# A change to a kernel

A Trainium2 kernel in raw Bass. Each change is traced through the code before it is run; then its result is given, and at the end why.

## The inputs

From the reference program:

~~~python
kernel_name = 'mk_adj_resnorm_d4_adj_r2_d7a6da'
~~~

The reference program's inputs, by name, type and shape:

~~~text
x: float32 [128, 64, 256]
adj: float32 [128, 64, 64]
nodemask: bool [128, 64]
L0_gnn_W_qkv: float32 [256, 1536]
L0_gnn_W_out: float32 [512, 256]
L0_gnn_b_out: float32 [256]
L1_gnn_W: float32 [256, 512]
L2_gnn_W1: float32 [512, 256]
L2_gnn_b1: float32 [512]
L2_gnn_gamma: float32 [512]
L2_gnn_beta: float32 [512]
L2_gnn_W2: float32 [256, 512]
L2_gnn_b2: float32 [256]
L3_gnn_Wqk: float32 [256, 256]
L3_gnn_bqk: float32 [256]
L3_gnn_Wl: float32 [256, 256]
L3_gnn_bl: float32 [256]
L3_gnn_Wr: float32 [256, 256]
L3_gnn_Wd: float32 [256, 1]
L3_gnn_bd: float32 [256]
~~~

## The kernel

This version passes the check below. Parts that the changes do not touch are left out, as marked.

~~~python
from contextlib import ExitStack
import concourse.bass as bass
from concourse import mybir
ALU = mybir.AluOpType
ACT = mybir.ActivationFunctionType
AX = mybir.AxisListType
F32 = mybir.dt.float32
F32R = mybir.dt.float32r
BF16 = mybir.dt.bfloat16
U8 = mybir.dt.uint8
P = 128
N = 64
D = 256
B = 128
H = 8
DH = 64
HID = 512
T = 4
GRP = B * N // (T * P)
TOK = T * P
C = D // P
HP = H // 2
HC = HID // P
NBIAS = HID + 3 * D
EPS_LN = 1e-5
MIX = 0.33
BIG = 2.0 ** 120
SCHEDULE = [
# ... lines 29 to 44 left out
FILLS = {"graph_a": ["ht"], "graph_b": ["cnt"], "graph_c": ["sym"], "graph_m": ["meanT"], "graph_d": ["gT"],
# ... lines 46 to 48 left out
BANK = {}
PER_BANK = [0] * 8
# ... lines 51 to 62 left out
BEFORE = {}
# ... lines 64 to 66 left out
READ_OUT = {
# ... lines 68 to 73 left out
PER = {
# ... lines 75 to 85 left out
    "spread_hi": 2, "spread_lo": 2, "relu_ready": 4, "stats_h": 4, "mv_h": 4, "var_h": 4, "rstd_h": 4, "h_ready": 4,
    "hT_hi": 4, "hT_lo": 4, "down_ready": 2,
    "sum2_ready": 2, "stats2": 4, "mv2": 4, "var2": 2, "rstd2": 2, "x3_ready": 2,
    "z_ready": 2, "gate_ready": 2, "xg_ready": 2, "turn3_hi": 2, "turn3_lo": 2, "qk_tanh": 2, "qk_hi": 2,
    "qk_lo": 2,
    "sim_ready": 1, "simsum": 1, "simeps": 1, "simrec": 1, "s_ready": 1, "sT_ready": 1, "agg3_hi": 2, "agg3_lo": 2,
    "sum3_ready": 2, "stats3": 4, "mv3": 4, "var3": 2, "rstd3": 2, "x4_ready": 2,
}
def graph_layers(nc, x, x_t, adj, adj_row0, mask_rows, wqkv, w_out, b_out, w_mean_t, w1_t, b1, gamma_c, beta_c, w2_t, b2,
                 wqk_t, bqk_c, wl_t, bl, wr_t, wd_r, bd_r, ident_c, ones3_c, mrow_c, out):
    with ExitStack() as ctx:
        def sb(name, shape, dt=F32):
            return ctx.enter_context(nc.sbuf_tensor(name, shape, dt))
        def split(name, shape):
            return [sb(name + "_hi", shape, F32R), sb(name + "_lo", shape, F32R)]
        def part(pair, *at):
            return [p[at] for p in pair]
        wq = split("wq", [P, C, H * DH])
        wk = split("wk", [P, C, H * DH])
        wv = split("wv", [P, C, H * DH])
        wo = split("wo", [P, HP, D])
        wm = split("wm", [P, 2 * C, D])
        w1 = split("w1", [P, C, HID])
        w2 = split("w2", [P, HC, D])
        wqk = split("wqk", [P, C, D])
        wlr = split("wlr", [P, 2 * C, D])
# ... lines 112 to 117 left out
        bout = sb("bout", [P, D])
        wd = sb("wd", [P, D])
        bd = sb("bd", [P, D])
        gam = sb("gam", [P, HC])
        bet = sb("bet", [P, HC])
        bqk = sb("bqk", [P, C])
# ... lines 124 to 139 left out
        prob = sb("prob", [P, T, HP, 2, N])
# ... lines 141 to 144 left out
        pT = sb("pT", [P, 2, HP, P])
# ... lines 146 to 151 left out
        meanA = sb("meanA", [P, T, P])
        meanT = sb("meanT", [P, T, P])
        hT0 = sb("hT0", [P, T, P])
        bhT = sb("bhT", [P, T, P])
# ... lines 156 to 164 left out
        hT = split("hT", [P, HC, TOK])
        x1T = part(hT, slice(None), slice(0, C))
        aggT = part(hT, slice(None), slice(C, 2 * C))
        qkT = x1T
        agg3 = aggT
        spT = split("spT", [P, C, TOK])
        xgT = spT
        r = sb("r", [P, T, HID])
        qkraw = r[:, 0:C, :]
        yw = sb("yw", [P, T, D])
        gate = r[:, C:2 * C, :].rearrange("p a (b d) -> p (a b) d", d=D)
        xg = yw
# ... lines 177 to 187 left out
        rstd = [sb(f"rstd{i}", [P, T]) for i in range(5)]
        def lent(ap, n, m):
            return ap.rearrange("p (c n) -> p c n", n=m)[:, 0:n, :]
        def flat(ap):
            return ap.rearrange("p t n -> p (t n)")
        probf = prob[:, :, :, :, :].rearrange("p t h e n -> p (t h e n)")
        raw_q, raw_k, raw_v = r[:, 0:2, :], r[:, 2:4, :], lent(flat(xl[1][:, :, :]), C, HID)
        raw_o, raw_m, raw_1 = xl[2][:, :, :], yw[:, :, :], lent(flat(xl[0][:, :, :]), C, HID)
        raw_2 = lent(probf[:, 0:HC * D], HC, D)
        raw_lr = lent(pT[:, :, :, :].rearrange("p t a n -> p (t a n)"), HC, D)
        raw_qk = lent(flat(hT0[:, :, :]), C, D)
        biasrow = probf[0:1, HC * D:HC * D + HID + 2 * D]
        trow = flat(meanT[0:1, :, :])[:, 0:D]
        rem = [flat(gmat[0:1, :, :]), flat(gT[0:1, :, :])]
        bank = [ctx.enter_context(nc.psum_tensor(f"bank{i}", [P, 512], F32)) for i in range(8)]
        SEM = {n: ctx.enter_context(nc.semaphore(n)) for n in PER}
        full = [ctx.enter_context(nc.semaphore(f"bank{i}_full")) for i in range(8)]
        weights_in = ctx.enter_context(nc.semaphore("weights_in"))
        qkv_in = ctx.enter_context(nc.semaphore("qkv_in"))
        bias_in = ctx.enter_context(nc.semaphore("bias_in"))
        t_full = ctx.enter_context(nc.semaphore("t_full"))
        t_ready = ctx.enter_context(nc.semaphore("t_ready"))
        bias_ready = ctx.enter_context(nc.semaphore("bias_ready"))
        weights_ready = ctx.enter_context(nc.semaphore("weights_ready"))
        early_in = ctx.enter_context(nc.semaphore("early_in"))
        zero_ready = ctx.enter_context(nc.semaphore("zero_ready"))
        parted = ctx.enter_context(nc.semaphore("parted"))
        setup_dve = ctx.enter_context(nc.semaphore("setup_dve"))
        def count(sem, g, k, back=0):
            n = g * PER[sem] + (k - back * PER[sem])
            return (zero_ready, 4) if isinstance(n, int) and n <= 0 else (SEM[sem], n)
        def apart(eng, g):
            if not isinstance(g, int):
                eng.sem_inc(parted, 1)
        def unit(k):
            return prob[:, k - k % 2:k - k % 2 + 2, :, k % 2, :]
        def rows_of(ap):
            return ap.rearrange("p t h n -> p (t h) n")
        def bank_of(fill, i):
            return bank[BANK[(fill, i)][0]]
        def filled(fill, i, g, back=0):
            b, c = BANK[(fill, i)]
            n = g * PER_BANK[b] + (c + 1 - back * PER_BANK[b])
            return (zero_ready, 4) if isinstance(n, int) and n <= 0 else (full[b], n)
        def emptied(fill, i, g):
            b, (f, j), back = BEFORE[(fill, i)]
            if f in ("s_even", "s_odd"):
                return count("shift_ready", g, 2 * j + 1 + (f == "s_odd"), back)
            return count(READ_OUT[f], g, j + 1, back)
        def now_full(ins, fill, i):
            ins.then_inc(full[BANK[(fill, i)][0]], 1)
# ... lines 239 to 247 left out
        def run(steps, n, a, b, c):
            group = {"N": n, "A": a, "B": b, "C": c}
            for stream, name, i in SCHEDULE:
                if group[stream] is not None and name in steps:
                    steps[name](group[stream], i)
# ... lines 253 to 260 left out
        def _(sp):
            sp.dma_start(mcst[:, :], mrow_c).then_inc(early_in, 16)
            sp.dma_start(ident[:, :], ident_c).then_inc(early_in, 16)
            sp.dma_start(onesf[:, :], ones3_c).then_inc(early_in, 16)
            wqkv_v = wqkv.rearrange("(c k) (h i d) -> i c k h d", k=P, h=H, i=3)
            def load(n, a, b):
                if n is not None:
                    sp.wait_ge(*count("xT_lo", n, 2, 1))
                    for c in range(C):
                        sp.dma_start(xTin[:, c, :], xT_g[n][:, c, :]).then_inc(SEM["xT_in"], 16)
                if a is not None:
                    sp.wait_ge(*count("mask_rows", a, 2, 1))
                    apart(sp, a)
                    sp.dma_start(masks[:, :], mask_g[a]).then_inc(SEM["mask_in"], 16)
                    sp.wait_ge(*count("mix_sum", a, 1, 1))
                    sp.dma_start(adjA[:, :, :], adj_g[a]).then_inc(SEM["adjA_in"], 16)
                    sp.wait_ge(*count("sum0_ready", a, 2, 1))
                    sp.dma_start(xin[:, :, :], x_g[a]).then_inc(SEM["x_in"], 16)
                if b is not None:
                    sp.wait_ge(*count("meanA_ready", b, 1, 1))
                    sp.wait_ge(*count("sim_ready", b, 1, 1))
                    if isinstance(b, int) and b == 0:
                        sp.wait_ge(zero_ready, 1)
                    for h in range(2):
                        sp.dma_start(adjB[h * N:(h + 1) * N, :, h * N:(h + 1) * N],
                                     adj_h[b, h]).then_inc(SEM["adjB_in"], 16)
            def store(b):
                for i in range(2):
                    sp.wait_ge(*count("x4_ready", b, i + 1))
                    sp.dma_start(out_g[b][:, 2 * i:2 * i + 2, :], xl[3][:, 2 * i:2 * i + 2, :]).then_inc(SEM["out_done"], 16)
            load(0, None, None)
            for i, w in enumerate((raw_q, raw_k, raw_v)):
                for c in range(C):
                    sp.dma_start(w[:, c, :].rearrange("p (h d) -> p h d", h=H), wqkv_v[i, c]).then_inc(qkv_in, 16)
            for dst, src in ((raw_2, w2_t), (raw_o, w_out), (raw_m, w_mean_t), (raw_1, w1_t), (raw_qk, wqk_t),
                             (raw_lr[:, 0:C, :], wl_t), (raw_lr[:, C:2 * C, :], wr_t)):
                sp.dma_start(dst, src.rearrange("(c k) n -> k c n", k=P)).then_inc(weights_in, 16)
            sp.dma_start(bqk[:, :], bqk_c).then_inc(weights_in, 16)
            sp.dma_start(row0[:, :], adj_row0).then_inc(weights_in, 16)
            load(1, 0, None)
            load(2, 1, 0)
            with sp.Fori(1, GRP - 2) as g:
                load(g + 2, g + 1, g)
                store(g - 1)
            load(None, GRP - 1, GRP - 2)
            store(GRP - 3)
            load(None, None, GRP - 1)
            store(GRP - 2)
            store(GRP - 1)
            sp.wait_ge(*count("out_done", GRP - 1, 32))
        @block.gpsimd
        def _(pool):
# ... lines 313 to 318 left out
            def bias_parts(src, lo, n):
                at = slice(lo, lo + n)
                first, second = rem[0][:, 0:n], rem[1][:, 0:n]
                before = split_steps[0]
                split_steps[0] += 6
                pool.tensor_copy(bias3[0:1, at], src).then_inc(bias_ready, 1)
                pool.wait_ge(bias_ready, before + 1)
                pool.tensor_tensor(first, src, bias3[0:1, at], ALU.subtract).then_inc(bias_ready, 1)
                pool.wait_ge(bias_ready, before + 2)
                pool.tensor_copy(bias3[32:33, at], first).then_inc(bias_ready, 1)
                pool.wait_ge(bias_ready, before + 3)
                pool.tensor_copy(second, bias3[32:33, at]).then_inc(bias_ready, 1)
                pool.wait_ge(bias_ready, before + 4)
                pool.tensor_tensor(second, first, second, ALU.subtract).then_inc(bias_ready, 1)
                pool.wait_ge(bias_ready, before + 5)
                pool.tensor_copy(bias3[64:65, at], second).then_inc(bias_ready, 1)
                pool.wait_ge(bias_ready, before + 6)
            pool.wait_ge(bias_in, 16 * 8)
            bias_parts(biasrow[:, 0:HID], 0, HID)
            bias_parts(biasrow[:, HID:HID + 2 * D], HID, 2 * D)
            def keys(g, i):
                if isinstance(g, int) and g == 0 and i == 1:
                    pool.wait_ge(t_ready, 1)
                    bias_parts(trow, HID + 2 * D, D)
            def residual(g, i):
                pool.wait_ge(*count("x_in", g, 16))
                pool.tensor_tensor(xin[:, :, :], xin[:, :, :],
                                   bout[:, :].rearrange("p (a d) -> p a d", a=1).broadcast_to([P, T, D]),
                                   ALU.add).then_inc(SEM["xb_ready"], 1)
            def inv_root(g, layer, name, lo, hi, k):
                pool.wait_ge(*count(f"mv{name}", g, hi))
                n = "_h" if layer == 4 else str(layer)
                apart(pool, g)
                pool.tensor_scalar(var[layer][:, lo:hi], mv[layer][:, lo:hi, 1], EPS_LN, None,
                                   ALU.add).then_inc(SEM[f"var{n}"], 1)
                pool.wait_ge(*count(f"var{n}", g, k + 1))
                pool.tensor_tensor(rstd[layer][:, lo:hi], var[layer][:, lo:hi], negh[:, lo:hi],
                                   ALU.pow).then_inc(SEM[f"rstd{n}"], 1)
            def graph_a(g, i):
                pool.wait_ge(*count("rdeg_ready", g, 1))
                pool.wait_ge(*count("adjB_in", g, 32))
                pool.wait_ge(*filled("meanT", 0, g, 1))
                pool.tensor_tensor(meanA[:, :, :], adjB[:, :, :],
                                   rdeg[:, :].rearrange("p (t a) -> p t a", a=1).broadcast_to([P, T, P]),
                                   ALU.mult).then_inc(SEM["meanA_ready"], 1)
            def graph_b(g, i):
                pool.wait_ge(*count("be_ready", g, 1))
                pool.wait_ge(*count("ht_ready", g, 1))
                pool.tensor_tensor(bhT[:, :, :], hT0[:, :, :],
                                   be[:, :].rearrange("p (t a) -> p t a", a=1).broadcast_to([P, T, P]),
                                   ALU.mult).then_inc(SEM["bht_ready"], 1)
            def gate_argument(g, i):
                pool.wait_ge(*filled("turn_h", HC - 1, g))
                pool.tensor_tensor(gate[:, :, :], wd[:, :].rearrange("p (a d) -> p a d", a=1).broadcast_to([P, T, D]),
                                   deg[:, :].rearrange("p (t a) -> p t a", a=1).broadcast_to([P, T, D]),
                                   ALU.mult).then_inc(SEM["z_ready"], 1)
                pool.wait_ge(*count("z_ready", g, 1))
                pool.tensor_tensor(gate[:, :, :], gate[:, :, :],
                                   bd[:, :].rearrange("p (a d) -> p a d", a=1).broadcast_to([P, T, D]),
                                   ALU.add).then_inc(SEM["z_ready"], 1)
            def split_low(g, i):
                for c in range(C):
                    pool.wait_ge(*count("xT_hi", g, c + 1))
                    pool.tensor_tensor(xT[1][:, c, :], xTin[:, c, :], xT[0][:, c, :].bitcast(F32),
                                       ALU.subtract).then_inc(SEM["xT_lo"], 1)
            steps = {
                "mask": residual, "k": keys, "graph_a": graph_a, "graph_b": graph_b, "gate": gate_argument, "split_low": split_low,
                "out0": lambda g, i: inv_root(g, 0, "0", 2 * i, 2 * i + 2, i),
                "mean": lambda g, i: inv_root(g, 1, "1", 2 * i, 2 * i + 2, i),
                "hyper": lambda g, i: inv_root(g, 2, "2", 2 * i, 2 * i + 2, i),
# ... lines 389 to 393 left out
        def _(act):
            def row(ap, n=P):
                return ap.rearrange("(a n) -> a n", a=1).broadcast_to([n, ap.shape[0]])
            act.dma_start(gam[:, :], gamma_c).then_inc(bias_in, 16)
            act.dma_start(bet[:, :], beta_c).then_inc(bias_in, 16)
            act.dma_start(biasrow[:, 0:HID], row(b1, 1)).then_inc(bias_in, 16)
            act.dma_start(biasrow[:, HID:HID + D], row(b2, 1)).then_inc(bias_in, 16)
            act.dma_start(biasrow[:, HID + D:HID + 2 * D], row(bl, 1)).then_inc(bias_in, 16)
            act.dma_start(bout[:, :], row(b_out)).then_inc(bias_in, 16)
            act.dma_start(wd[:, :], row(wd_r)).then_inc(bias_in, 16)
            act.dma_start(bd[:, :], row(bd_r)).then_inc(bias_in, 16)
            def split(g, i):
                for c in range(C):
                    act.wait_ge(*count("xT_in", g, 32))
                    act.wait_ge(*filled("v", T - 1, g, 1))
                    act.activation(xT[0][:, c, :], xTin[:, c, :], ACT.Copy).then_inc(SEM["xT_hi"], 1)
            def copy_out(g, fill, i, dst, ready, func=ACT.Copy, **kw):
                act.wait_ge(*filled(fill, i, g))
                src = bank_of(fill, i)
                act.activation(dst, src[:, :], func, **kw).then_inc(SEM[ready], 1)
            def mixmat(g, i):
                act.wait_ge(*count("adjA_in", g, 16))
                act.activation(expA[:, :, :], adjA[:, :, :], ACT.Exp, scale=-1.0).then_inc(SEM["expA_ready"], 1)
            def val(g, i):
                act.wait_ge(*filled("v", i, g))
                src = bank_of("v", i)[:, :].rearrange("n (p e d) -> n e p d", e=2, d=DH)
                for gr in range(2):
                    for e in range(2):
                        ins = act.activation(v[e * N:(e + 1) * N, i, gr, :, :], src[gr * N:(gr + 1) * N, e], ACT.Copy)
                ins.then_inc(SEM["v_ready"], 1)
            def shift(g, k):
                act.wait_ge(*count("shift_ready", g, k + 1))
                act.activation(rows_of(unit(k)), rows_of(unit(k)), ACT.Exp,
                               scale=float(DH) ** -0.5).then_inc(SEM["exp_ready"], 1)
            def pv(g, i):
                act.wait_ge(*filled("oT", i, g))
                src = bank_of("oT", i)
                ins = act.activation(oT[0][:, :, (i % 2) * P:(i % 2 + 1) * P],
                                     src[:, :].rearrange("p (a n) -> p a n", a=HP), ACT.Copy)
                ins.then_inc(SEM["oT_hi"], 1)
            def graph_a(g, i):
                act.wait_ge(*filled("ht", 0, g))
                src = bank_of("ht", 0)
                ins = act.activation(flat(hT0[:, :, :]), src[:, 0:T * P // 2].bitcast(BF16), ACT.Copy)
                ins.then_inc(SEM["ht_ready"], 1)
            def up(g, i):
                copy_out(g, "up", i, r[:, i, :], "relu_ready", ACT.Relu)
            def down(g, i):
                copy_out(g, "down", i, flat(yw[:, 2 * i:2 * i + 2, :]), "down_ready")
            def hyper(g, i):
                act.wait_ge(*count("z_ready", g, 2))
                act.activation(gate[:, 2 * i:2 * i + 2, :], gate[:, 2 * i:2 * i + 2, :], ACT.Tanh,
                               scale=0.5).then_inc(SEM["gate_ready"], 1)
            def qk(g, i):
                copy_out(g, "qk", i, qkraw[:, i, :], "qk_tanh", ACT.Tanh, scale=0.25, bias=bqk[:, i:i + 1])
            steps = {
                "split": split, "mixmat": mixmat, "v": val, "shift": shift, "pv": pv, "graph_a": graph_a, "up": up,
                "down": down, "hyper": hyper, "qk": qk,
# ... lines 452 to 466 left out
        def _(dve):
            done = [0]
            def setup(ins):
                done[0] += 1
                ins.then_inc(setup_dve, 1)
                dve.wait_ge(setup_dve, done[0])
# ... lines 473 to 475 left out
            done[0] = 2
            def split_weight(pair, src):
                setup(dve.tensor_copy(pair[0][:, :, :], src))
                dve.tensor_tensor(pair[1][:, :, :], src, pair[0][:, :, :].bitcast(F32),
                                  ALU.subtract).then_inc(weights_ready, 1)
            dve.wait_ge(qkv_in, 16 * 3 * C)
            split_weight(wq, raw_q)
            split_weight(wk, raw_k)
            split_weight(wv, raw_v)
            def other_weights():
                dve.wait_ge(weights_in, 16 * 9)
                dve.wait_ge(bias_in, 16 * 8)
                dve.wait_ge(t_full, 1)
                dve.tensor_copy(trow, bank[7][0:1, 0:D]).then_inc(t_ready, 1)
                for c in range(HC):
                    ins = dve.tensor_scalar(raw_2[:, c, :], raw_2[:, c, :], gam[:, c:c + 1], None, ALU.mult)
                setup(ins)
                setup(dve.tensor_scalar(raw_lr, raw_lr, 0.5, None, ALU.mult))
                setup(dve.tensor_scalar(bqk[:, :], bqk[:, :], 0.5, None, ALU.mult))
                for pair, src in ((wo, raw_o), (wm, raw_m), (w1, raw_1), (w2, raw_2), (wqk, raw_qk), (wlr, raw_lr)):
                    split_weight(pair, src)
            def wide(ap, n):
                return ap.rearrange("p (t a) -> p t a", a=1).broadcast_to([ap.shape[0], ap.shape[1], n])
            def low_part(g, fill, i, lo, hi, name):
                dve.wait_ge(*count(f"{name}_hi", g, i + 1))
                src = bank_of(fill, i)[:, :]
                if len(lo.shape) == 3:
                    src = src.rearrange("p (a n) -> p a n", a=lo.shape[1])
                dve.tensor_tensor(lo, src, hi.bitcast(F32), ALU.subtract).then_inc(SEM[f"{name}_lo"], 1)
            def low_chunk(pair, fill, name):
                return lambda g, i: low_part(g, fill, i, pair[1][:, i, :], pair[0][:, i, :], name)
            def pv(g, i):
                at = slice((i % 2) * P, (i % 2 + 1) * P)
                low_part(g, "oT", i, oT[1][:, :, at], oT[0][:, :, at], "oT")
            def keys(g, i):
                if isinstance(g, int) and g == 0 and i == 1:
                    other_weights()
            def norm(g, layer, src, lo, hi):
                n = "_h" if layer == 4 else str(layer)
                for t in range(lo, hi):
                    dve.bn_stats(stats[layer][:, t, :], src[:, t, :]).then_inc(SEM[f"stats{n}"], 1)
                for t in range(lo, hi):
                    dve.wait_ge(*count(f"stats{n}", g, t + 1))
                    apart(dve, g)
                    dve.bn_aggr(mv[layer][:, t, :], stats[layer][:, t, :]).then_inc(SEM[f"mv{n}"], 1)
            def scale(g, layer, x, lo, hi, ready, k):
                n = "_h" if layer == 4 else str(layer)
                dve.wait_ge(*count(f"rstd{n}", g, k + 1))
                for t in range(lo, hi):
                    ins = dve.tensor_scalar(x[:, t, :], x[:, t, :], mv[layer][:, t, 0:1],
                                            rstd[layer][:, t:t + 1], ALU.subtract, ALU.mult)
                ins.then_inc(SEM[ready], 1)
# ... lines 528 to 571 left out
            def out0(g, i):
                lo, hi = 2 * i, 2 * i + 2
                dve.wait_ge(*filled("out0", i, g))
                src = bank_of("out0", i)
                dve.wait_ge(*count("xb_ready", g, 1))
                ins = dve.tensor_tensor(flat(xl[0][:, lo:hi, :]), src[:, :], flat(xin[:, lo:hi, :]), ALU.add)
                ins.then_inc(SEM["sum0_ready"], 1)
                dve.wait_ge(*count("sum0_ready", g, i + 1))
                norm(g, 0, xl[0], lo, hi)
# ... lines 581 to 611 left out
            def mean(g, i):
                lo, hi = 2 * i, 2 * i + 2
                dve.wait_ge(*filled("mean", i, g))
                src = bank_of("mean", i)
                dve.wait_ge(*count("x1_ready", g, 2))
                dve.wait_ge(*count("out_done", g, 32, 1))
                ins = dve.scalar_tensor_tensor(out=flat(xl[1][:, lo:hi, :]), in0=src[:, :], scalar=0.0,
                                               in1=flat(xl[0][:, lo:hi, :]), op0=ALU.max, op1=ALU.add)
                ins.then_inc(SEM["sum1_ready"], 1)
                dve.wait_ge(*count("sum1_ready", g, i + 1))
                norm(g, 1, xl[1], lo, hi)
            def up(g, i):
                dve.wait_ge(*count("relu_ready", g, i + 1))
                norm(g, 4, r, i, i + 1)
                if i > 0:
                    scale(g, 4, r, i - 1, i, "h_ready", i - 1)
                if i == T - 1:
                    scale(g, 4, r, i, i + 1, "h_ready", i)
            def qk(g, i):
                dve.wait_ge(*count("qk_tanh", g, i + 1))
                dve.tensor_scalar(qkT[0][:, i, :], qkraw[:, i, :], 1.0, None, ALU.add).then_inc(SEM["qk_hi"], 1)
                dve.wait_ge(*count("qk_hi", g, i + 1))
                dve.scalar_tensor_tensor(out=qkT[1][:, i, :], in0=qkraw[:, i, :], scalar=1.0,
                                         in1=qkT[0][:, i, :].bitcast(F32), op0=ALU.add,
                                         op1=ALU.subtract).then_inc(SEM["qk_lo"], 1)
            def hyper(g, i):
                lo, hi = 2 * i, 2 * i + 2
                dve.wait_ge(*filled("hyper", i, g))
                src = bank_of("hyper", i)
                dve.wait_ge(*count("x2_ready", g, 2))
                ins = dve.scalar_tensor_tensor(out=flat(xl[2][:, lo:hi, :]), in0=flat(xl[1][:, lo:hi, :]), scalar=2.0,
                                               in1=src[:, :], op0=ALU.mult, op1=ALU.add)
                ins.then_inc(SEM["sum2_ready"], 1)
                dve.wait_ge(*count("sum2_ready", g, i + 1))
                norm(g, 2, xl[2], lo, hi)
# ... lines 647 to 654 left out
            def simi(g, i):
                dve.wait_ge(*filled("sim", 0, g))
                src = bank_of("sim", 0)
                dve.wait_ge(*count("adjB_in", g, 32))
                ins = dve.tensor_tensor(flat(sim[:, :, :]), src[:, :], flat(adjB[:, :, :]), ALU.mult)
                ins.then_inc(SEM["sim_ready"], 1)
                dve.wait_ge(*count("sim_ready", g, 1))
                dve.tensor_reduce(simsum[:, :], sim[:, :, :], AX.X, ALU.add).then_inc(SEM["simsum"], 1)
                dve.wait_ge(*count("simsum", g, 1))
                dve.tensor_scalar(simeps[:, :], simsum[:, :], 64e-6, None, ALU.add).then_inc(SEM["simeps"], 1)
                dve.wait_ge(*count("simeps", g, 1))
                dve.reciprocal(simrec[:, :], simeps[:, :]).then_inc(SEM["simrec"], 1)
                dve.wait_ge(*count("simrec", g, 1))
                dve.tensor_tensor(smat[:, :, :], sim[:, :, :], wide(simrec[:, :], P), ALU.mult).then_inc(SEM["s_ready"], 1)
            def out3(g, i):
                lo, hi = 2 * i, 2 * i + 2
# ... lines 671 to 675 left out
                dve.wait_ge(*count("sum3_ready", g, i + 1))
                norm(g, 3, xl[3], lo, hi)
            steps = {
                "mask": mask, "mixmat": mixmat, "k": keys, "shift": shift, "soft": soft, "pv": pv, "out0": out0,
                "graph_a": graph_a, "graph_b": graph_b, "graph_c": graph_c, "mean": mean, "up": up, "hyper": hyper,
                "qk": qk, "sim": simi, "out3": out3, "gated": gated,
                "scale0": lambda g, i: scale(g, 0, xl[0], 2 * i, 2 * i + 2, "x1_ready", i),
# ... lines 683 to 689 left out
        @block.tensor
        def _(pe):
            pe.wait_ge(setup_dve, 2)
            pe.wait_ge(weights_in, 16 * 9)
            pe.wait_ge(bias_in, 16 * 8)
            for c in range(HC):
                ins = pe.matmul(bank[7][0:1, 0:D], bet[:, c:c + 1], raw_2[:, c, :], start=(c == 0), stop=(c == HC - 1))
            ins.then_inc(t_full, 1)
            pe.wait_ge(weights_ready, 3)
            def product(out_ap, pairs, bias=None):
                if bias is not None:
                    pe.matmul(out_ap, ones3[0:96, :], bias3[:, bias[0]:bias[1]], start=True, stop=False)
                for j, (l, rr) in enumerate(pairs):
                    pe.matmul(out_ap, l[0], rr[0], start=(bias is None and j == 0), stop=False)
                    pe.matmul(out_ap, l[0], rr[1], start=False, stop=False)
                    ins = pe.matmul(out_ap, l[1], rr[0], start=False, stop=(j == len(pairs) - 1))
                return ins
            def tile_of(pair, c, t):
                return [x[:, c, t * P:(t + 1) * P] for x in pair]
            def chunk(pair, c, cols=slice(None)):
                return [x[:, c, cols] for x in pair]
            def mixmat(g, i):
                pe.wait_ge(*count("mask_rows", g, 2))
                pe.wait_ge(*emptied("mixmat", 0, g))
                dst = bank_of("mixmat", 0)
                apart(pe, g)
                for t in range(T):
                    ins = pe.matmul(dst[:, t * N:(t + 1) * N], mi[:, t, :], mj[:, t, :],
                                    start=True, stop=True)
                now_full(ins, "mixmat", 0)
            def proj(name, w, g, i):
                pe.wait_ge(*count("xT_lo", g, 2))
                pe.wait_ge(*emptied(name, i, g))
                dst = bank_of(name, i)
                now_full(product(dst[:, :], [(chunk(w, c, slice(i * P, (i + 1) * P)), chunk(xT, c)) for c in range(C)]), name, i)
            def val(g, i):
                pe.wait_ge(*emptied("v", i, g))
                dst = bank_of("v", i)
                now_full(product(dst[:, :], [(tile_of(xT, c, i), chunk(wv, c)) for c in range(C)]), "v", i)
            def score(g, i):
                if isinstance(g, int) and g == 0 and i == 0:
                    pe.wait_ge(weights_ready, 9)
                    pe.wait_ge(bias_ready, 18)
                pe.wait_ge(*count("q_ready", g, HP))
                pe.wait_ge(*count("k_ready", g, HP))
                pe.wait_ge(*emptied("s_odd", i, g))
                dst = [bank_of("s_even", i), bank_of("s_odd", i)]
                apart(pe, g)
                for e in range(2):
                    for k in range(2):
                        pe.matmul(dst[e][:, k * HP * N:(k + 1) * HP * N], mi[:, 2 * i + k, :],
                                  mj[:, 2 * i + k:2 * i + k + 1, :].broadcast_to([4, HP, N]),
                                  start=(k == 0), stop=False, skip_group_check=True)
                ins = None
                for k in range(2):
                    for p in range(HP):
                        for gr in range(2):
                            for e in range(2):
                                tok = slice((2 * i + k) * P + gr * N, (2 * i + k) * P + (gr + 1) * N)
                                col = (k * HP + p) * N
                                ins0, ins = ins, pe.matmul(dst[e][gr * N:(gr + 1) * N, col:col + N],
                                                qT[e * DH:(e + 1) * DH, p, tok], kT[e * DH:(e + 1) * DH, p, tok],
                                                start=False, stop=(k == 1 and p == HP - 1), skip_group_check=True)
                now_full(ins0, "s_even", i)
                now_full(ins, "s_odd", i)
# ... lines 755 to 762 left out
            def pv(g, i):
                pe.wait_ge(*count("pT_ready", g, i + 1))
                pe.wait_ge(*count("v_ready", g, i + 1))
                pe.wait_ge(*emptied("oT", i, g))
                dst = bank_of("oT", i)
                apart(pe, g)
                for p in range(HP):
                    for gr in range(2):
                        for e in range(2):
                            rows = slice(e * N, (e + 1) * N)
                            ins = pe.matmul(dst[rows, p * P + gr * N:p * P + (gr + 1) * N], v[rows, i, gr, p, :],
                                            pT[rows, i % 2, p, gr * N:(gr + 1) * N], start=True, stop=True,
                                            skip_group_check=True)
                now_full(ins, "oT", i)
            def two_tiles(name, i, pairs_of, bias=None):
                dst = bank_of(name, i)
                for k in range(2):
                    ins = product(dst[:, k * D:(k + 1) * D], pairs_of(2 * i + k), bias)
                now_full(ins, name, i)
            def out0(g, i):
                pe.wait_ge(*count("oT_lo", g, 2 * i + 2))
                pe.wait_ge(*emptied("out0", i, g))
                two_tiles("out0", i, lambda t: [(tile_of(oT, p, t % 2), chunk(wo, p)) for p in range(HP)])
            def turned(name, g, i, src, ready, n):
# ... lines 787 to 791 left out
                now_full(ins, name, i)
            def graph_a(g, i):
                pe.wait_ge(*count("edge_ready", g, 1))
                pe.wait_ge(*emptied("ht", 0, g))
# ... lines 796 to 830 left out
            def gathered(name, g, i, src, mat):
                pe.wait_ge(*emptied(name, i, g))
                dst = bank_of(name, i)
                for t in range(T):
                    ins = pe.matmul(dst[:, t * P:(t + 1) * P], src[:, t, i * P:(i + 1) * P], mat[:, t, :],
                                    start=True, stop=True)
                now_full(ins, name, i)
            def agg(g, i):
                pe.wait_ge(*count("meanT_ready", g, 1))
                gathered("agg", g, i, xl[0], meanT)
            def mean(g, i):
                pe.wait_ge(*count("turn1_lo", g, 2))
                pe.wait_ge(*count("agg_lo", g, 2))
                two_tiles("mean", i, lambda t: [(tile_of(x1T, c, t), chunk(wm, c)) for c in range(C)]
                          + [(tile_of(aggT, c, t), chunk(wm, C + c)) for c in range(C)])
            def spread(g, i):
                pe.wait_ge(*count("x2_ready", g, 2))
                pe.wait_ge(*count("gT_ready", g, 1))
                gathered("spread", g, i, xl[1], gT)
            def up(g, i):
                pe.wait_ge(*count("spread_lo", g, 2))
                pe.wait_ge(*emptied("up", i, g))
                dst = bank_of("up", i)
                now_full(product(dst[:, :], [(tile_of(spT, c, i), chunk(w1, c)) for c in range(C)], (0, HID)), "up", i)
            def down(g, i):
                pe.wait_ge(*count("hT_lo", g, HC))
                pe.wait_ge(*emptied("down", i, g))
                two_tiles("down", i, lambda t: [(tile_of(hT, c, t), chunk(w2, c)) for c in range(HC)],
                          (HID + 2 * D, NBIAS))
            def hyper(g, i):
                pe.wait_ge(*count("down_ready", g, i + 1))
                pe.wait_ge(*emptied("hyper", i, g))
                dst = bank_of("hyper", i)
                for k in range(2):
                    half = dst[:, k * D:(k + 1) * D]
                    pe.matmul(half, ones3[0:96, :], bias3[:, HID:HID + D], start=True, stop=False)
                    ins = pe.matmul(half, gT[:, 2 * i + k, :], yw[:, 2 * i + k, :], start=False, stop=True)
                now_full(ins, "hyper", i)
            def qk(g, i):
                pe.wait_ge(*count("turn3_lo", g, 2))
                pe.wait_ge(*emptied("qk", i, g))
                dst = bank_of("qk", i)
                now_full(product(dst[:, :], [(chunk(wqk, c, slice(i * P, (i + 1) * P)), chunk(xgT, c)) for c in range(C)]), "qk", i)
            def simi(g, i):
                pe.wait_ge(*count("qk_lo", g, 2))
                pe.wait_ge(*emptied("sim", 0, g))
                dst = bank_of("sim", 0)
                for t in range(T):
                    ins = product(dst[:, t * P:(t + 1) * P], [(tile_of(qkT, c, t), tile_of(qkT, c, t)) for c in range(C)])
                now_full(ins, "sim", 0)
            def turn_s(g, i):
                pe.wait_ge(*count("s_ready", g, 1))
                pe.wait_ge(*emptied("turn_s", 0, g))
                dst = bank_of("turn_s", 0)
                for t in range(T):
                    ins = pe.transpose(dst[:, t * P:(t + 1) * P], smat[:, t, :], ident[:, :])
                now_full(ins, "turn_s", 0)
            def agg3_(g, i):
                pe.wait_ge(*count("sT_ready", g, 1))
                gathered("agg3", g, i, xg, sT)
            def out3(g, i):
                pe.wait_ge(*count("agg3_lo", g, 2))
                pe.wait_ge(*emptied("out3", i, g))
                two_tiles("out3", i, lambda t: [(tile_of(agg3, c, t), chunk(wlr, c)) for c in range(C)]
                          + [(tile_of(xgT, c, t), chunk(wlr, C + c)) for c in range(C)], (HID + D, HID + 2 * D))
# ... lines 896 to 907 left out
def kernel(**inputs):
# ... lines 909 to 936 left out
    for name, arr in arrays.items():
        arr = _np.ascontiguousarray(arr)
        maps[f"in_{name}"] = arr
        args.append(nc.dram_tensor(f"in_{name}", arr.shape, _mybir.dt.from_np(arr.dtype), kind="ExternalInput").ap())
    out = nc.dram_tensor("out_x", (B, N, D), F32, kind="ExternalOutput").ap()
# ... lines 942 to 945 left out
~~~

## The check

Each version is built for the chip and then run in the instruction-level simulator with its race detector on. The run must end, and the outputs must be finite and agree with the reference within bounds. A version can fail by a data race, a semaphore race, a deadlock, NaN or inf, wrong values, a read of memory that it has not written, or a refusal by the build. The simulator fills memory that was never written with NaN and refuses most reads of bytes that still belong to an earlier tile.

## Change 1, to the kernel above

~~~diff
--- before.py
+++ after.py
@@ -86,8 +86,7 @@
     "spread_hi": 2, "spread_lo": 2, "relu_ready": 4, "stats_h": 4, "mv_h": 4, "var_h": 4, "rstd_h": 4, "h_ready": 4,
     "hT_hi": 4, "hT_lo": 4, "down_ready": 2,
     "sum2_ready": 2, "stats2": 4, "mv2": 4, "var2": 2, "rstd2": 2, "x3_ready": 2,
-    "z_ready": 2, "gate_ready": 2, "xg_ready": 2, "turn3_hi": 2, "turn3_lo": 2, "qk_tanh": 2, "qk_hi": 2,
-    "qk_lo": 2,
+    "z_ready": 2, "gate_ready": 2, "xg_ready": 2, "turn3_hi": 2, "turn3_lo": 2, "qk_tanh": 2, "qk_ready": 2,
     "sim_ready": 1, "simsum": 1, "simeps": 1, "simrec": 1, "s_ready": 1, "sT_ready": 1, "agg3_hi": 2, "agg3_lo": 2,
     "sum3_ready": 2, "stats3": 4, "mv3": 4, "var3": 2, "rstd3": 2, "x4_ready": 2,
 }
@@ -165,12 +164,11 @@
         hT = split("hT", [P, HC, TOK])
         x1T = part(hT, slice(None), slice(0, C))
         aggT = part(hT, slice(None), slice(C, 2 * C))
-        qkT = x1T
         agg3 = aggT
         spT = split("spT", [P, C, TOK])
         xgT = spT
         r = sb("r", [P, T, HID])
-        qkraw = r[:, 0:C, :]
+        qkT = r[:, 0:C, :]
         yw = sb("yw", [P, T, D])
         gate = r[:, C:2 * C, :].rearrange("p a (b d) -> p (a b) d", d=D)
         xg = yw
@@ -190,20 +188,18 @@
             return ap.rearrange("p (c n) -> p c n", n=m)[:, 0:n, :]
         def flat(ap):
             return ap.rearrange("p t n -> p (t n)")
-        probf = prob[:, :, :, :, :].rearrange("p t h e n -> p (t h e n)")
         raw_q, raw_k, raw_v = r[:, 0:2, :], r[:, 2:4, :], lent(flat(xl[1][:, :, :]), C, HID)
         raw_o, raw_m, raw_1 = xl[2][:, :, :], yw[:, :, :], lent(flat(xl[0][:, :, :]), C, HID)
-        raw_2 = lent(probf[:, 0:HC * D], HC, D)
-        raw_lr = lent(pT[:, :, :, :].rearrange("p t a n -> p (t a n)"), HC, D)
+        raw_2, raw_lr = lent(flat(raw_q), HC, D), lent(flat(raw_k), HC, D)
         raw_qk = lent(flat(hT0[:, :, :]), C, D)
-        biasrow = probf[0:1, HC * D:HC * D + HID + 2 * D]
+        b1row, b2row = flat(bhT[0:1, :, :]), flat(meanA[0:1, :, :])
         trow = flat(meanT[0:1, :, :])[:, 0:D]
         rem = [flat(gmat[0:1, :, :]), flat(gT[0:1, :, :])]
         bank = [ctx.enter_context(nc.psum_tensor(f"bank{i}", [P, 512], F32)) for i in range(8)]
         SEM = {n: ctx.enter_context(nc.semaphore(n)) for n in PER}
         full = [ctx.enter_context(nc.semaphore(f"bank{i}_full")) for i in range(8)]
         weights_in = ctx.enter_context(nc.semaphore("weights_in"))
-        qkv_in = ctx.enter_context(nc.semaphore("qkv_in"))
+        qkv_in = [ctx.enter_context(nc.semaphore(f"{n}_weights_in")) for n in "qkv"]
         bias_in = ctx.enter_context(nc.semaphore("bias_in"))
         t_full = ctx.enter_context(nc.semaphore("t_full"))
         t_ready = ctx.enter_context(nc.semaphore("t_ready"))
@@ -289,12 +285,20 @@
                     sp.wait_ge(*count("x4_ready", b, i + 1))
                     sp.dma_start(out_g[b][:, 2 * i:2 * i + 2, :], xl[3][:, 2 * i:2 * i + 2, :]).then_inc(SEM["out_done"], 16)
             load(0, None, None)
+            def matrix(dst, src):
+                sp.dma_start(dst, src.rearrange("(c k) n -> k c n", k=P)).then_inc(weights_in, 16)
             for i, w in enumerate((raw_q, raw_k, raw_v)):
                 for c in range(C):
-                    sp.dma_start(w[:, c, :].rearrange("p (h d) -> p h d", h=H), wqkv_v[i, c]).then_inc(qkv_in, 16)
-            for dst, src in ((raw_2, w2_t), (raw_o, w_out), (raw_m, w_mean_t), (raw_1, w1_t), (raw_qk, wqk_t),
-                             (raw_lr[:, 0:C, :], wl_t), (raw_lr[:, C:2 * C, :], wr_t)):
-                sp.dma_start(dst, src.rearrange("(c k) n -> k c n", k=P)).then_inc(weights_in, 16)
+                    sp.dma_start(w[:, c, :].rearrange("p (h d) -> p h d", h=H), wqkv_v[i, c]).then_inc(qkv_in[i], 16)
+            matrix(raw_o, w_out)
+            matrix(raw_1, w1_t)
+            sp.wait_ge(weights_ready, 1)
+            matrix(raw_2, w2_t)
+            matrix(raw_m, w_mean_t)
+            matrix(raw_qk, wqk_t)
+            sp.wait_ge(weights_ready, 2)
+            matrix(raw_lr[:, 0:C, :], wl_t)
+            matrix(raw_lr[:, C:2 * C, :], wr_t)
             sp.dma_start(bqk[:, :], bqk_c).then_inc(weights_in, 16)
             sp.dma_start(row0[:, :], adj_row0).then_inc(weights_in, 16)
             load(1, 0, None)
@@ -333,11 +337,12 @@
                 pool.wait_ge(bias_ready, before + 5)
                 pool.tensor_copy(bias3[64:65, at], second).then_inc(bias_ready, 1)
                 pool.wait_ge(bias_ready, before + 6)
-            pool.wait_ge(bias_in, 16 * 8)
-            bias_parts(biasrow[:, 0:HID], 0, HID)
-            bias_parts(biasrow[:, HID:HID + 2 * D], HID, 2 * D)
-            def keys(g, i):
-                if isinstance(g, int) and g == 0 and i == 1:
+            def biases(g, i):
+                if isinstance(g, int) and g == 0 and i == 0:
+                    pool.wait_ge(bias_in, 16 * 8)
+                    bias_parts(b1row, 0, HID)
+                    bias_parts(b2row, HID, 2 * D)
+                if isinstance(g, int) and g == 0 and i == 3:
                     pool.wait_ge(t_ready, 1)
                     bias_parts(trow, HID + 2 * D, D)
             def residual(g, i):
@@ -382,7 +387,7 @@
                     pool.tensor_tensor(xT[1][:, c, :], xTin[:, c, :], xT[0][:, c, :].bitcast(F32),
                                        ALU.subtract).then_inc(SEM["xT_lo"], 1)
             steps = {
-                "mask": residual, "k": keys, "graph_a": graph_a, "graph_b": graph_b, "gate": gate_argument, "split_low": split_low,
+                "mask": residual, "pv": biases, "graph_a": graph_a, "graph_b": graph_b, "gate": gate_argument, "split_low": split_low,
                 "out0": lambda g, i: inv_root(g, 0, "0", 2 * i, 2 * i + 2, i),
                 "mean": lambda g, i: inv_root(g, 1, "1", 2 * i, 2 * i + 2, i),
                 "hyper": lambda g, i: inv_root(g, 2, "2", 2 * i, 2 * i + 2, i),
@@ -396,9 +401,9 @@
                 return ap.rearrange("(a n) -> a n", a=1).broadcast_to([n, ap.shape[0]])
             act.dma_start(gam[:, :], gamma_c).then_inc(bias_in, 16)
             act.dma_start(bet[:, :], beta_c).then_inc(bias_in, 16)
-            act.dma_start(biasrow[:, 0:HID], row(b1, 1)).then_inc(bias_in, 16)
-            act.dma_start(biasrow[:, HID:HID + D], row(b2, 1)).then_inc(bias_in, 16)
-            act.dma_start(biasrow[:, HID + D:HID + 2 * D], row(bl, 1)).then_inc(bias_in, 16)
+            act.dma_start(b1row, row(b1, 1)).then_inc(bias_in, 16)
+            act.dma_start(b2row[:, 0:D], row(b2, 1)).then_inc(bias_in, 16)
+            act.dma_start(b2row[:, D:2 * D], row(bl, 1)).then_inc(bias_in, 16)
             act.dma_start(bout[:, :], row(b_out)).then_inc(bias_in, 16)
             act.dma_start(wd[:, :], row(wd_r)).then_inc(bias_in, 16)
             act.dma_start(bd[:, :], row(bd_r)).then_inc(bias_in, 16)
@@ -445,7 +450,7 @@
                 act.activation(gate[:, 2 * i:2 * i + 2, :], gate[:, 2 * i:2 * i + 2, :], ACT.Tanh,
                                scale=0.5).then_inc(SEM["gate_ready"], 1)
             def qk(g, i):
-                copy_out(g, "qk", i, qkraw[:, i, :], "qk_tanh", ACT.Tanh, scale=0.25, bias=bqk[:, i:i + 1])
+                copy_out(g, "qk", i, qkT[:, i, :], "qk_tanh", ACT.Tanh, scale=0.25, bias=bqk[:, i:i + 1])
             steps = {
                 "split": split, "mixmat": mixmat, "v": val, "shift": shift, "pv": pv, "graph_a": graph_a, "up": up,
                 "down": down, "hyper": hyper, "qk": qk,
@@ -478,22 +483,9 @@
                 setup(dve.tensor_copy(pair[0][:, :, :], src))
                 dve.tensor_tensor(pair[1][:, :, :], src, pair[0][:, :, :].bitcast(F32),
                                   ALU.subtract).then_inc(weights_ready, 1)
-            dve.wait_ge(qkv_in, 16 * 3 * C)
-            split_weight(wq, raw_q)
-            split_weight(wk, raw_k)
-            split_weight(wv, raw_v)
-            def other_weights():
-                dve.wait_ge(weights_in, 16 * 9)
-                dve.wait_ge(bias_in, 16 * 8)
-                dve.wait_ge(t_full, 1)
-                dve.tensor_copy(trow, bank[7][0:1, 0:D]).then_inc(t_ready, 1)
-                for c in range(HC):
-                    ins = dve.tensor_scalar(raw_2[:, c, :], raw_2[:, c, :], gam[:, c:c + 1], None, ALU.mult)
-                setup(ins)
-                setup(dve.tensor_scalar(raw_lr, raw_lr, 0.5, None, ALU.mult))
-                setup(dve.tensor_scalar(bqk[:, :], bqk[:, :], 0.5, None, ALU.mult))
-                for pair, src in ((wo, raw_o), (wm, raw_m), (w1, raw_1), (w2, raw_2), (wqk, raw_qk), (wlr, raw_lr)):
-                    split_weight(pair, src)
+            for k, (pair, src) in enumerate(((wq, raw_q), (wk, raw_k), (wv, raw_v))):
+                dve.wait_ge(qkv_in[k], 16 * C)
+                split_weight(pair, src)
             def wide(ap, n):
                 return ap.rearrange("p (t a) -> p t a", a=1).broadcast_to([ap.shape[0], ap.shape[1], n])
             def low_part(g, fill, i, lo, hi, name):
@@ -504,12 +496,31 @@
                 dve.tensor_tensor(lo, src, hi.bitcast(F32), ALU.subtract).then_inc(SEM[f"{name}_lo"], 1)
             def low_chunk(pair, fill, name):
                 return lambda g, i: low_part(g, fill, i, pair[1][:, i, :], pair[0][:, i, :], name)
+            def other_weights(i):
+                if i == 0:
+                    dve.wait_ge(weights_in, 16 * 9)
+                    split_weight(wo, raw_o)
+                    split_weight(w1, raw_1)
+                if i == 1:
+                    split_weight(wm, raw_m)
+                    split_weight(wqk, raw_qk)
+                if i == 2:
+                    setup(dve.tensor_scalar(raw_lr, raw_lr, 0.5, None, ALU.mult))
+                    setup(dve.tensor_scalar(bqk[:, :], bqk[:, :], 0.5, None, ALU.mult))
+                    split_weight(wlr, raw_lr)
+                if i == 3:
+                    dve.wait_ge(bias_in, 16 * 8)
+                    dve.wait_ge(t_full, 1)
+                    dve.tensor_copy(trow, bank[7][0:1, 0:D]).then_inc(t_ready, 1)
+                    for c in range(HC):
+                        ins = dve.tensor_scalar(raw_2[:, c, :], raw_2[:, c, :], gam[:, c:c + 1], None, ALU.mult)
+                    setup(ins)
+                    split_weight(w2, raw_2)
             def pv(g, i):
+                if isinstance(g, int) and g == 0:
+                    other_weights(i)
                 at = slice((i % 2) * P, (i % 2 + 1) * P)
                 low_part(g, "oT", i, oT[1][:, :, at], oT[0][:, :, at], "oT")
-            def keys(g, i):
-                if isinstance(g, int) and g == 0 and i == 1:
-                    other_weights()
             def norm(g, layer, src, lo, hi):
                 n = "_h" if layer == 4 else str(layer)
                 for t in range(lo, hi):
@@ -629,11 +640,7 @@
                     scale(g, 4, r, i, i + 1, "h_ready", i)
             def qk(g, i):
                 dve.wait_ge(*count("qk_tanh", g, i + 1))
-                dve.tensor_scalar(qkT[0][:, i, :], qkraw[:, i, :], 1.0, None, ALU.add).then_inc(SEM["qk_hi"], 1)
-                dve.wait_ge(*count("qk_hi", g, i + 1))
-                dve.scalar_tensor_tensor(out=qkT[1][:, i, :], in0=qkraw[:, i, :], scalar=1.0,
-                                         in1=qkT[0][:, i, :].bitcast(F32), op0=ALU.add,
-                                         op1=ALU.subtract).then_inc(SEM["qk_lo"], 1)
+                dve.tensor_scalar(qkT[:, i, :], qkT[:, i, :], 1.0, None, ALU.add).then_inc(SEM["qk_ready"], 1)
             def hyper(g, i):
                 lo, hi = 2 * i, 2 * i + 2
                 dve.wait_ge(*filled("hyper", i, g))
@@ -676,7 +683,7 @@
                 dve.wait_ge(*count("sum3_ready", g, i + 1))
                 norm(g, 3, xl[3], lo, hi)
             steps = {
-                "mask": mask, "mixmat": mixmat, "k": keys, "shift": shift, "soft": soft, "pv": pv, "out0": out0,
+                "mask": mask, "mixmat": mixmat, "shift": shift, "soft": soft, "pv": pv, "out0": out0,
                 "graph_a": graph_a, "graph_b": graph_b, "graph_c": graph_c, "mean": mean, "up": up, "hyper": hyper,
                 "qk": qk, "sim": simi, "out3": out3, "gated": gated,
                 "scale0": lambda g, i: scale(g, 0, xl[0], 2 * i, 2 * i + 2, "x1_ready", i),
@@ -690,12 +697,6 @@
         @block.tensor
         def _(pe):
             pe.wait_ge(setup_dve, 2)
-            pe.wait_ge(weights_in, 16 * 9)
-            pe.wait_ge(bias_in, 16 * 8)
-            for c in range(HC):
-                ins = pe.matmul(bank[7][0:1, 0:D], bet[:, c:c + 1], raw_2[:, c, :], start=(c == 0), stop=(c == HC - 1))
-            ins.then_inc(t_full, 1)
-            pe.wait_ge(weights_ready, 3)
             def product(out_ap, pairs, bias=None):
                 if bias is not None:
                     pe.matmul(out_ap, ones3[0:96, :], bias3[:, bias[0]:bias[1]], start=True, stop=False)
@@ -717,19 +718,27 @@
                     ins = pe.matmul(dst[:, t * N:(t + 1) * N], mi[:, t, :], mj[:, t, :],
                                     start=True, stop=True)
                 now_full(ins, "mixmat", 0)
+            def beta_row():
+                pe.wait_ge(weights_in, 16 * 9)
+                pe.wait_ge(bias_in, 16 * 8)
+                for c in range(HC):
+                    ins = pe.matmul(bank[7][0:1, 0:D], bet[:, c:c + 1], raw_2[:, c, :], start=(c == 0),
+                                    stop=(c == HC - 1))
+                ins.then_inc(t_full, 1)
             def proj(name, w, g, i):
+                if isinstance(g, int) and g == 0 and i == 0:
+                    pe.wait_ge(weights_ready, 1 if name == "q" else 2)
                 pe.wait_ge(*count("xT_lo", g, 2))
                 pe.wait_ge(*emptied(name, i, g))
                 dst = bank_of(name, i)
                 now_full(product(dst[:, :], [(chunk(w, c, slice(i * P, (i + 1) * P)), chunk(xT, c)) for c in range(C)]), name, i)
             def val(g, i):
+                if isinstance(g, int) and g == 0 and i == 0:
+                    pe.wait_ge(weights_ready, 3)
                 pe.wait_ge(*emptied("v", i, g))
                 dst = bank_of("v", i)
                 now_full(product(dst[:, :], [(tile_of(xT, c, i), chunk(wv, c)) for c in range(C)]), "v", i)
             def score(g, i):
-                if isinstance(g, int) and g == 0 and i == 0:
-                    pe.wait_ge(weights_ready, 9)
-                    pe.wait_ge(bias_ready, 18)
                 pe.wait_ge(*count("q_ready", g, HP))
                 pe.wait_ge(*count("k_ready", g, HP))
                 pe.wait_ge(*emptied("s_odd", i, g))
@@ -780,6 +789,9 @@
                     ins = product(dst[:, k * D:(k + 1) * D], pairs_of(2 * i + k), bias)
                 now_full(ins, name, i)
             def out0(g, i):
+                if isinstance(g, int) and g == 0 and i == 0:
+                    beta_row()
+                    pe.wait_ge(weights_ready, 4)
                 pe.wait_ge(*count("oT_lo", g, 2 * i + 2))
                 pe.wait_ge(*emptied("out0", i, g))
                 two_tiles("out0", i, lambda t: [(tile_of(oT, p, t % 2), chunk(wo, p)) for p in range(HP)])
@@ -839,6 +851,9 @@
                 pe.wait_ge(*count("meanT_ready", g, 1))
                 gathered("agg", g, i, xl[0], meanT)
             def mean(g, i):
+                if isinstance(g, int) and g == 0 and i == 0:
+                    pe.wait_ge(weights_ready, 9)
+                    pe.wait_ge(bias_ready, 18)
                 pe.wait_ge(*count("turn1_lo", g, 2))
                 pe.wait_ge(*count("agg_lo", g, 2))
                 two_tiles("mean", i, lambda t: [(tile_of(x1T, c, t), chunk(wm, c)) for c in range(C)]
@@ -872,11 +887,13 @@
                 dst = bank_of("qk", i)
                 now_full(product(dst[:, :], [(chunk(wqk, c, slice(i * P, (i + 1) * P)), chunk(xgT, c)) for c in range(C)]), "qk", i)
             def simi(g, i):
-                pe.wait_ge(*count("qk_lo", g, 2))
+                pe.wait_ge(*count("qk_ready", g, 2))
                 pe.wait_ge(*emptied("sim", 0, g))
                 dst = bank_of("sim", 0)
                 for t in range(T):
-                    ins = product(dst[:, t * P:(t + 1) * P], [(tile_of(qkT, c, t), tile_of(qkT, c, t)) for c in range(C)])
+                    for c in range(C):
+                        tile = qkT[:, c, t * P:(t + 1) * P]
+                        ins = pe.matmul(dst[:, t * P:(t + 1) * P], tile, tile, start=(c == 0), stop=(c == C - 1))
                 now_full(ins, "sim", 0)
             def turn_s(g, i):
                 pe.wait_ge(*count("s_ready", g, 1))
~~~

### Trace

1. The hunks, in order.
- PER: `qk_hi` and `qk_lo` go, `qk_ready` (2) arrives.
- `qkT` becomes the fp32 view `r[:, 0:C, :]`; `qkraw` and the split alias on `hT` go.
- Staging views: `raw_2` and `raw_lr` move onto `raw_q` and `raw_k` (r), `b1row` onto `bhT`, `b2row` onto `meanA`; `qkv_in` becomes three semaphores.
- SP: reordered weight DMAs, with waits on `weights_ready` 1 and 2.
- Pool: the prologue `pool.wait_ge(bias_in, 16 * 8)` and the bias splits move into the step `pv`.
- ACT: new bias row destinations, and `qk` writes `qkT`.
- DVE: per-matrix waits; `other_weights(i)` spread over pv 0..3; `qk` is one in-place add; `keys` dropped.
- PE: `beta_row` moves to out0 0; waits on `weights_ready` are spread out; `simi` uses plain fp32 products.

2. Do the new staging views fit? `flat(raw_q)` is 2*512 = 1024 elements, and HC*D = 4*256 = 1024. `bhT[0:1]` flat is 4*128 = 512 = HID. `meanA[0:1]` flat is 512 = 2*D. The shapes agree.

3. Does `raw_2` overwrite `raw_q` too early? SP runs `sp.wait_ge(weights_ready, 1)` before `matrix(raw_2, w2_t)`. DVE's first increment is on the low-part subtract of wq, which follows the awaited high copy, so both reads of raw_q are over. `raw_lr` waits for 2, after wk. Closed by those two waits.

4. Counts. weights_in: raw_o, raw_1, raw_2, raw_m, raw_qk, two halves of raw_lr, bqk and row0 give 9, and the waits ask 16*9. qkv_in[k]: C = 2 DMAs, wait 32. weights_ready: wq 1, wk 2, wv 3, wo 4, w1 5, wm 6, wqk 7, wlr 8, w2 9. PE asks q 1, k 2, v 3, out0 4, mean 9. All match. bias_ready: three calls of six give 18; PE asks 18 in mean 0.

5. Could SP and DVE block each other? DVE needs qkv_in[0], issued before SP's first wait, and then qkv_in[1], also issued earlier. SP therefore passes both waits. DVE at pv 3 waits `t_full`, which PE raises in out0 0. The oT buffer has two slots (`(i % 2) * P`), and ACT's pv 2 waits only for the oT fill, so out0 0 must be ahead of pv 2 on PE for slot 0 to be safe. Then t_full precedes pv 3. The SCHEDULE itself is left out, so this order is inferred. No cycle shows in the printed lines.

6. Does `beta_row` disturb bank 7? It writes `bank[7][0:1, 0:D]` with `start` at c = 0 and has no `emptied` wait. DVE reads the bank only at pv 3. The BANK table is left out, so whether bank 7 holds a live fill there is unknown. It stays an open risk and is not counted as a finding.

7. Are other staging bytes still live when a compute step writes them? raw_1 (xl[0]) and raw_o (xl[2]) are split in pv 0, before out0 0 writes xl[0]. raw_m (yw) and raw_qk (hT0) are split in pv 1; `down` and `graph_a` write them. `graph_a` reads adjB, which `load` fetches for b, a trip behind a. That puts it after pv of graph 0, as far as the hidden schedule allows the inference.

8. `qkT` in r: ACT writes the tanh, DVE waits `qk_tanh` and adds in place, and PE waits `qk_ready` 2 before `simi`. Both matmul operands are fp32, start is at c = 0 and stop at c = 1. Can the next graph's relu write r before sim has read it? ACT's `up` waits for the PE fill `up`, which follows mean and turn1 of that graph. The old qkT lay in the very bytes that turn1 writes, so turn1 of the next graph already had to follow sim. PE matmuls complete in program order, so the relu write comes later. This holds by the fill wait.

9. The removed Pool wait. Before, `pool.wait_ge(bias_in, 16 * 8)` stood in Pool's prologue, ahead of every step. It covered b1, b2 and bl, and also everything else on that semaphore: `bout`, `wd`, `bd`, `gam`, `bet`. Who on Pool reads these?
- `gate_argument` reads wd and bd. It waits for turn_h of graph 0, far behind pv 0.
- `residual`, under the step name "mask", reads `bout[:, :]`. Its only wait is `count("x_in", g, 16)`.

10. Where does the bias_in wait stand now? It is in `biases`, at g == 0, i == 0 of step "pv". Is "mask" of graph 0 before "pv" 0 in the list? Pool, ACT, DVE and PE walk the same SCHEDULE. The PE's `score` reads `mi` and `mj`, the mask rows, and `mixmat` waits `mask_rows`. DVE has `mask` under the same name, then `shift` on the scores, then `soft`, then `pv`. If mask came after shift on DVE's in-order stream, scores could not be formed from valid masks. So "mask" of graph 0 precedes "pv" 0, and Pool executes `residual(0)` before its bias_in wait. The DVE mask body is left out, but its place is fixed by these uses.

11. Does another chain order the bout DMA before that read? The write is `act.dma_start(bout[:, :], row(b_out)).then_inc(bias_in, 16)` on ACT's queue. Pool's earlier step `split_low` waits `xT_hi`, an ACT activation issued after the DMA. Issuing is not landing: the Trainium skill's DMA page says only the full semaphore increment shows that data has arrived. x_in comes from SP's queue; SP waited weights_ready 1 and 2, which rest on qkv_in and not on bias_in. DVE now waits bias_in only at pv 3, and PE only in `beta_row`, both later. DMAs from different queues are unordered. Pool's lines 313 to 318 are hidden, but the explicit wait in the old text stood directly after `bias_parts`, and nothing printed suggests a second one.

12. Consequence by trip: for g = 0, Pool reads bout for `xin + bout` with no edge from the DMA write. In later graphs Pool has passed the bias_in wait. By timing the bout DMA probably lands long before x_in, so values would likely be right, yet the detector looks for an ordering and finds none. PE and ACT: bqk's halving at pv 2 precedes ACT `qk`, through later semaphores. `row0` is read only in hidden lines, and PE's and DVE's earlier weights_in waits have moved too; that is a second possible exposure.

13. Weighing: the unordered `bout` write and read is present on every schedule and is met early, before pv of graph 0. The bank 7 reuse and the row0 reader are only possible. Counts, shapes and progress hold. The forecast is a data race on `bout` between the ACT-queue DMA and Pool's `residual(0)`.

Verdict before the run: it fails with a data race (chance of passing: 10 in 100).

### Result

The version failed with a data race.

~~~text
RaceCondition: Single-core race (core 0)
READ(bout) without proper synchronization with prior op WRITE(bout) that updates bias_in to 96, but this READ only waited on bias_in >= 0. The prior op is SDMA packets on HWDGE queue of Activation (qActDynamicHW) engines 0,1,2,3,4,5,6,7,8,9,10,11,12,13,14,15 (#5 on engine 0).
Prior Instruction I-583 : ACT DMACopy out=[dt.float32@bout_set:[[256, 128], [1, 256]]] in=[dt.float32@in_b_out_set:[[0, 128], [1, 256]]] queue=qActDynamicHW mode=Copy oob_is_err=True cce_op=AluOpType.bypass single_packet=False ant_dge_precooked=True  update:S[bias_in]+=16
Current Instruction I-212 :  PL TensorTensor wait:S[x_in]>=16 out=[dt.float32@xin_set:[[1024, 128], [1, 1024]]] in=[dt.float32@xin_set:[[1024, 128], [1, 1024]], dt.float32@bout_set:[[256, 128], [0, 4], [1, 256]]] op=AluOpType.add  update:S[xb_ready]++1
~~~

## Trying a fix

Steps 9 to 12 found this fault: `residual(0)` on Pool (I-212) waits only for `x_in` 16, while the write of `bout` (I-583) brings `bias_in` to 96. A repair that waits on `bias_in` must give that read the full count, 128; a wait inside `residual` leaves `split_low` and the deferred bias splits free.

~~~diff
--- before.py
+++ after.py
@@ -347,4 +347,6 @@
                     bias_parts(trow, HID + 2 * D, D)
             def residual(g, i):
+                if isinstance(g, int) and g == 0:
+                    pool.wait_ge(bias_in, 16 * 8)
                 pool.wait_ge(*count("x_in", g, 16))
                 pool.tensor_tensor(xin[:, :, :], xin[:, :, :],
~~~

Eight ACT DMAs raise `bias_in` to exactly 128 and none of them waits on Pool, so the new wait is reachable and covers `bout`; later graphs follow it in Pool's order, as do the reads of `wd` and `bd`. What remains is a fault hidden behind this one: the unguarded reuse of bank 7 by `beta_row`, or a reader of `row0` in left-out lines. Neither can be settled from the printed text, so the odds stay moderate. Chance of passing: 70 in 100.

The patched version passed the check.

The pass confirms that the full count, placed before graph 0's read, cures the race. The patched version was not run on a chip. "leaves `split_low` and the deferred bias splits free" goes too far: a step that Pool runs before graph 0's `residual` is free, but the wait holds back every Pool step behind it, the bias splits among them, and the later wait in `biases` is then already met. So part of the deferral is given up. The doubts about bank 7 and `row0` were guesses at left-out lines.

## Why change 1 failed

The rule is the one that the Trainium skill's DMA page gives: a reader is ordered behind a DMA only by the full completion count, and DMAs on different queues do not order each other. Before the change, Pool's prologue wait gave that order to every later Pool step, `residual` included. A chip has the same hole: if the `bout` data came late, graph 0 would add stale bytes. Whether that timing occurs was not run.

The trace in hindsight. The forecast was right, by the right cause. Steps 9 to 11 decided it.

Step 10 inferred that "mask" precedes "pv" in the left-out SCHEDULE, and step 11 took it that the hidden Pool lines hold no earlier `bias_in` wait. The message bears out both for graph 0. Steps 5, 6 and 7 also leaned on the hidden schedule or bank table. The doubts about bank 7 (step 6) and `row0` (step 12) concern code that the repair leaves alone; the patched version has the same lines, and the check reported nothing there.

To carry over. When a wait on a DMA semaphore moves into a later step, list every buffer that the DMAs on that semaphore fill, and find each one's first reader on that engine and on any engine that was ordered only through it. A reader that is no longer behind a wait for the full count, on its own engine or through a chain of semaphores, and that nothing else orders behind the DMA, is cured by one put before it.
